# A change to a kernel

A Trainium2 kernel in raw Bass. Each change is traced through the code before it is run; then its result is given, and at the end why.

## The inputs

From the reference program:

~~~python
kernel_name = 'mk_seq_preln_d1_jaxref_r4_2fe606'
~~~

The reference program's inputs, by name, type and shape:

~~~text
L0_attn_hidden_states: float32 [1, 4096, 1024]
L0_attn_in_proj_w: float32 [1024, 4096]
L0_attn_conv_w: float32 [2048, 4]
L0_attn_conv_b: float32 [2048]
L0_attn_x_proj_w: float32 [96, 2048]
L0_attn_dt_proj_w: float32 [2048, 64]
L0_attn_dt_bias: float32 [2048]
L0_attn_A_log: float32 [2048, 16]
L0_attn_D_param: float32 [2048]
L0_attn_out_proj_w: float32 [1024, 2048]
L0_attn_dt_ln_w: float32 [64]
L0_attn_B_ln_w: float32 [16]
L0_attn_C_ln_w: float32 [16]
L0_ffn_q_scales: float32 [1024, 32]
L0_ffn_q_vals: int32 [1024, 32, 32]
L0_ffn_bias: float32 [1024]
~~~

## The kernel

This version passes the check below. Parts that the changes do not touch are left out, as marked.

~~~python
from contextlib import ExitStack
import concourse.bass as bass
from concourse import mybir
ALU = mybir.AluOpType
ACT = mybir.ActivationFunctionType
AX = mybir.AxisListType
F32 = mybir.dt.float32
I32 = mybir.dt.int32
ds = bass.ds
P = 128
L, H, DIN, N, R, KC = 4096, 1024, 2048, 16, 64, 4
QB = 32
T = 256
NC = L // T
TT = T // P
KH = H // P
PAIRS = DIN // (2 * P)
TILES = DIN // P
E = R + 2 * N
EO = E + 1
BC = R + 1
NQ = 4
GW = NQ * T
HALF = GW // 2
UNITS = 4 * NQ
# ... lines 26 to 31 left out
class Stages:
    def __init__(self, c):
        self.c = c
        self.parity = c % 2
        self.scan = 0 <= c < NC
        self.inproj = 0 <= c + 1 < NC
        self.outproj = 0 <= c - 1 < NC
        self.ffn = 0 <= c - 2 < NC
        self.norm1 = 0 <= c + 2 < NC
    def x_job(self, last):
        return 0 <= self.c + (2 if last else 1) < NC
    def next_scan(self, last):
        return self.inproj if last else self.scan
    def before(self, first):
        return Stages(self.c - 1) if first else self
def after(n):
    return max(n, 0) + 1
def landed(n):
    return 16 * after(n)
# ... lines 51 to 56 left out
def build_program(nc, x, win, wout, wf_codes, wf_scales, ffn_bias, xproj, dtw_in, convw_in, convb_in,
                  alog_in, dparam_in, lnw_in, out):
    ctx = ExitStack()
    with ctx:
        def sb(name, shape, dt=F32):
            return ctx.enter_context(nc.sbuf_tensor(name, shape, dt))
# ... lines 63 to 65 left out
        def sem(name):
            sems.append(ctx.enter_context(nc.semaphore(name)))
            return sems[-1]
        dma_sems = []
        def dsem(name):
            dma_sems.append(ctx.enter_context(nc.semaphore(name)))
# ... lines 72 to 77 stand in the diff
        wz = sb("wz", [P, KH, 2 * P])
        wo = sb("wo", [P, TILES, P])
        wf = sb("wf", [P, KH, P])
# ... lines 81 to 83 left out
        convw = sb("convw", [P, TILES * KC])
# ... lines 85 to 88 left out
        ident = sb("ident", [P, P])
# ... lines 90 to 92 left out
        xhist = sb("xhist", [P, TILES, KC - 1])
        xrow = sb("xrow", [P, TT, H])
        xnT = sb("xnT", [P, 2, KH, T])
        bst1 = sb("bst1", [P, TT, 12])
        mv1 = sb("mv1", [P, TT, 2])
        rstd1 = sb("rstd1", [P, TT])
        nmr1 = sb("nmr1", [P, 2, TT])
        bst2 = sb("bst2", [P, TT, 12])
# ... lines 101 to 106 stand in the diff
        ssn = sb("ssn", [P, TT, EO])
        sq = sb("sq", [P, TT, E])
        ssq = sb("ssq", [P, 6])
# ... lines 110 to 124 left out
        half = sb("half", [P, 4, HALF])
        ybuf = sb("ybuf", [P, 2 * PAIRS, 2 * T])
        x2 = sb("x2", [P, 2, TT * H])
        x2nT = sb("x2nT", [P, KH, T])
        hb = [pb(f"hb{i}", [P, UW]) for i in range(4)]
        ys = [pb("ys0", [P, 2 * T]), pb("ys1", [P, 2 * T])]
        gx = pb("gx", [P, 2 * T])
        g1 = pb("g1", [P, 2 * T])
        consts_in, xrow_in, xres_in, out_st = dsem("consts_in"), dsem("xrow_in"), dsem("xres_in"), dsem("out_st")
        wx_in, wz_in, wo_in, wf_in, dtw_in_s = dsem("wx_in"), dsem("wz_in"), dsem("wo_in"), dsem("wf_in"), dsem("dtw_in_s")
        xc_st, bc_st = dsem("xc_st"), dsem("bc_st")
        xc_in = [dsem(f"xc_in{i}") for i in range(2)]
# ... lines 137 to 147 stand in the diff
        sp_act, exps, first_decays = sem("sp_act"), sem("exps"), sem("first_decays")
        dx0, dx1, kept = sem("dx0"), sem("dx1"), sem("kept")
        rms_sq, rms_ln, rms_r, rms_ready, ss_evac = (sem("rms_sq"), sem("rms_ln"), sem("rms_r"), sem("rms_ready"),
                                                     sem("ss_evac"))
        l1_ln, l1_r, l1_nm, l1_ready, l1_evac = (sem("l1_ln"), sem("l1_r"), sem("l1_nm"), sem("l1_ready"),
                                                 sem("l1_evac"))
# ... lines 154 to 166 stand in the diff
            def _(sp):
                for s in sems:
                    sp.sem_inc(s, 1)
                for s in dma_sems:
                    sp.sem_inc(s, 16)
        x_rows = x.rearrange("(c t p) h -> c p t h", p=P, t=TT)
        out_rows = out.rearrange("(c t p) h -> c p t h", p=P, t=TT)
# ... lines 174 to 179 stand in the diff
                                                                          (3, 2))]
        wo_thirds = [flat[5], flat[4][:, 0:TILES * P], flat[4][:, TILES * P:2 * TILES * P]]
        wo_home = [wo_thirds[j % 3] for j in range(PAIRS)]
        def pair_weights(q):
            return wo[:].rearrange("p (k a) b -> p k (a b)", k=KH) if q < PAIRS and q % 2 else wx[:]
# ... lines 185 to 188 left out
        def pair_bank(q):
            return hb[0] if q < PAIRS and q % 2 else gx
# ... lines 191 to 194 left out
        def _(sp):
            def load_pair(q):
# ... lines 197 to 199 left out
                sp.dma_start(pair_weights(q), win[q % PAIRS].rearrange("p (a b) -> p a b", a=KH)).then_inc(done, 16)
            def start_scales(b):
                sp.dma_start(codes, wf_codes[b]).then_inc(codes_in, 16)
                for r in range(P // QB):
                    sp.dma_start(scales[r * QB:(r + 1) * QB, :],
                                 wf_scales[b, r:r + 1, :].to_broadcast([QB, KH * P])).then_inc(scales_in, 16)
# ... lines 206 to 211 stand in the diff
                load_pair(1)
                for dst, src in ((xprojw[:].rearrange("p a b -> p (a b)"), xproj), (a_neg[:], alog_in),
                                 (convw[:], convw_in), (convb[:], convb_in), (dparam[:], dparam_in),
                                 (biasb[:], ffn_bias.partition_broadcast(P))):
                    sp.dma_start(dst, src).then_inc(consts_in, 16)
                sp.wait_ge(zeroed, after(8))
                sp.dma_start(lnw[0:R, :], lnw_in[0:R, :]).then_inc(consts_in, 16)
                sp.dma_start(lnw[BC:EO, :], lnw_in[R:E, :]).then_inc(consts_in, 16)
# ... lines 220 to 222 left out
            sp.dma_start(wz[:].rearrange("p a b -> p (a b)"), win[PAIRS]).then_inc(wz_in, 16)
            for q in range(2, PAIRS + 1):
                load_pair(q)
# ... lines 226 to 236 stand in the diff
                sp.wait_ge(ss_evac, after(chunk + 1))
                sp.dma_start(bc_dram[chunk], ssmT[BC:EO, :]).then_inc(bc_st, 16)
                sp.dma_start(b0_dram[chunk].unsqueeze(1), ssmT[BC:BC + N, 0:1]).then_inc(bc_st, 16)
                sp.wait_ge(bc_st, landed(2 * (chunk + 1)))
                sp.dma_start(b0[:, chunk % 2, :], b0_dram[chunk].partition_broadcast(P)).then_inc(b0_in, 16)
            def load_b(chunk, q):
                if chunk > 0:
                    sp.wait_ge(dbxs, after(8 * (chunk * PAIRS - 1) + NQ + q + 1))
                sp.dma_start(bb[:, NQ * q:NQ * (q + 1), :].rearrange("p n t -> p (n t)"),
                             bc_dram[chunk, NQ * q:NQ * (q + 1), :].rearrange("n t -> (n t)")
                             .partition_broadcast(P)).then_inc(bb_in[q], 16)
            def load_c(chunk, q):
                if chunk > 0:
                    sp.wait_ge(hcs, after(UNITS * (chunk * PAIRS - 1) + 2 * (NQ + q) + 2))
                sp.dma_start(cb[:, NQ * q:NQ * (q + 1), :].rearrange("p n t -> p (n t)"),
                             bc_dram[chunk, N + NQ * q:N + NQ * (q + 1), :].rearrange("n t -> (n t)")
                             .partition_broadcast(P)).then_inc(cb_in[q], 16)
            bc_rows(0)
            for q in range(NQ):
# ... lines 256 to 260 left out
            def iteration(st, c):
                if not st.inproj:
                    sp.wait_ge(xc_st, landed(NC * PAIRS))
                def step(j):
                    S = c * PAIRS + j
                    first, pre, last = j == 0, j == PAIRS - 2, j == PAIRS - 1
                    zz = st.next_scan(last)
                    nx = Stages(c + 1) if last else st
                    nx_last = j == PAIRS - 2
                    jn = 0 if last else j + 1
                    j_x = 0 if nx_last else 1 if last else j + 2
                    if first and st.before(first).ffn:
                        sp.wait_ge(f_add, after(PAIRS * (c - 2)))
                        sp.dma_start(out_rows[c - 3], x2_rows(1 - st.parity)).then_inc(out_st, 16)
                    if first and st.outproj:
                        sp.wait_ge(out_st, landed(c - 2))
# ... lines 277 to 281 left out
                    if st.ffn:
                        sp.wait_ge(wf_st, landed(KH))
                        sp.wait_ge(f_mm, after(S - 2 * PAIRS))
                        sp.dma_start(wf[:].rearrange("p a b -> p (a b)"), wf_dram[j]).then_inc(wf_in, 16)
                    if first and st.norm1:
# ... lines 287 to 289 left out
                    if nx.x_job(nx_last):
                        load_pair(S + PAIRS + 2)
                    if last and st.inproj:
# ... lines 293 to 296 left out
                    if nx.outproj:
                        sp.wait_ge(o_mm, after(S - PAIRS + 1))
                        sp.dma_start(wo[:].rearrange("p a b -> p (a b)"), wout[jn]).then_inc(wo_in, 16)
                    if nx.next_scan(nx_last):
                        sp.wait_ge(dt_mm, after(S + 2))
                        sp.dma_start(dtw[:], dtw_in[j_x]).then_inc(dtw_in_s, 16)
                    if last and st.inproj:
# ... lines 304 to 309 stand in the diff
                steps(c, step)
            iterations(iteration)
            LAST = NC * PAIRS
# ... lines 313 to 316 left out
            def store_columns(chunk, half):
                h = slice(half * H // 2, (half + 1) * H // 2)
                sp.wait_ge(f_add, after(PAIRS * chunk + (half + 1) * PAIRS // 2))
                sp.dma_start(out_rows[chunk][:, :, h], x2_rows(chunk % 2)[:, :, h]).then_inc(out_st, 16)
            sp.wait_ge(x_mm, after(LAST))
            sp.wait_ge(z_mm, after(LAST))
            for j in range(1, 5):
                load_wf(j)
            sp.wait_ge(hcs, after(UNITS * (LAST - 1) + 12))
            load_wo(1)
            sp.wait_ge(f_mm, after(LAST - 2 * PAIRS))
            load_wf(0)
            sp.wait_ge(f_add, after(LAST - 2 * PAIRS))
            sp.dma_start(out_rows[NC - 3], x2_rows((NC - 3) % 2)).then_inc(out_st, 16)
            sp.wait_ge(out_st, landed(NC - 2))
            sp.dma_start(x2_rows((NC - 1) % 2), x_rows[NC - 1]).then_inc(xres_in, 16)
            sp.wait_ge(dbxs, after(8 * LAST))
            sp.wait_ge(hcs, after(UNITS * LAST))
# ... lines 335 to 337 left out
            for j in range(3, PAIRS):
                sp.wait_ge(o_mm, after(LAST - PAIRS + j - 2))
                load_wo(j)
            for half in range(2):
                store_columns(NC - 2, half)
            for half in range(2):
                store_columns(NC - 1, half)
            sp.wait_ge(out_st, landed(NC + 2))
        @block.gpsimd
        def _(pool):
            nc.gpsimd.memset(ident[:], 0.0).then_inc(id_zero, 1)
            nc.gpsimd.memset(eps_ln[:], EPS_LN).then_inc(zeroed, 1)
            nc.gpsimd.memset(eps_rms[:], EPS_RMS).then_inc(zeroed, 1)
            nc.gpsimd.memset(hstate[:], 0.0).then_inc(zeroed, 1)
            nc.gpsimd.memset(xhist[:], 0.0).then_inc(zeroed, 1)
            nc.gpsimd.memset(ssn[:], 1.0).then_inc(zeroed, 1)
            nc.gpsimd.memset(dt[:], FAR).then_inc(zeroed, 1)
            nc.gpsimd.memset(dtx[:], 1.0).then_inc(zeroed, 1)
            nc.gpsimd.memset(lnw[:], 1.0).then_inc(zeroed, 1)
# ... lines 357 to 362 stand in the diff
                nc.gpsimd.tensor_tensor(bb[:, lo:hi, 0], carried[:, a * N + lo:a * N + hi], inflow0[:, a, lo:hi],
                                        ALU.add).then_inc(b_first, 1)
            def group_of_b(S, k, chunk):
                a, q = divmod(k, NQ)
                fresh = S % PAIRS == 0 and a == 0
                pool.wait_ge(bb_in[q], landed(chunk + 1))
# ... lines 369 to 371 left out
                if fresh:
                    replace_first(a, NQ * q, NQ * (q + 1))
# ... lines 374 to 378 left out
                pool.wait_ge(scans, after(UNITS * S + 2 * k - 2))
                if k == 0:
                    pool.wait_ge(dtx_ready, after(S + 1))
                nc.gpsimd.tensor_tensor(
                    dbx[:, k % 2, :].rearrange("p (n t) -> p n t", n=NQ),
                    dtx[:, S % 2, a, :].unsqueeze(1).to_broadcast([P, NQ, T]),
                    bb[:, NQ * q:NQ * (q + 1), :], ALU.mult).then_inc(dbxs, 1)
# ... lines 386 to 391 stand in the diff
                pool.wait_ge(l2_ready, after(2 * (chunk + 1)))
                pool.wait_ge(consts_in, landed(8))
                w = H // 4
                rows = x2_rows(chunk % 2)[:, :, i * w:(i + 1) * w]
                nc.gpsimd.tensor_tensor(rows, rows, biasb[:, i * w:(i + 1) * w].unsqueeze(1).to_broadcast([P, TT, w]),
                                        ALU.add).then_inc(bias_add, 1)
            def inflow_of(S):
                chunk, j = divmod(S, PAIRS)
                pool.wait_ge(sp_act, after(S + 1))
                pool.wait_ge(xc_in[S % 2], landed(S // 2 + 1))
                nc.gpsimd.tensor_tensor(dtx0[:], dt0[:, S % 2, :], xcs[:, S % 2, 0:2 * T:T], ALU.mult
                                        ).then_inc(dtx0_ready, 1)
                pool.wait_ge(dbxs, after(8 * (S - 1)))
                nc.gpsimd.tensor_tensor(dtx[:, S % 2, :, 1:T], dt[:, S % 2, :, 1:T],
                                        xcs[:, S % 2, :].rearrange("p (a t) -> p a t", a=2)[:, :, 1:T], ALU.mult
                                        ).then_inc(dtx_ready, 1)
            def carry_of(S):
                chunk, j = divmod(S, PAIRS)
                pool.wait_ge(dtx0_ready, after(S + 1))
                pool.wait_ge(b0_in, landed(chunk + 1))
                pool.wait_ge(b_first, after(first_inflows(S)))
                nc.gpsimd.tensor_tensor(inflow0[:], dtx0[:].unsqueeze(2).to_broadcast([P, 2, N]),
                                        b0[:, chunk % 2, :].unsqueeze(1).to_broadcast([P, 2, N]), ALU.mult
# ... lines 415 to 417 left out
                nc.gpsimd.tensor_tensor(carried[:], decay0[:], hstate[:, 2 * j * N:2 * (j + 1) * N], ALU.mult
                                        ).then_inc(carry, 1)
            def iteration(st, c):
                def step(j):
                    S = c * PAIRS + j
                    first, pre, last = j == 0, j == PAIRS - 2, j == PAIRS - 1
                    zz = st.next_scan(last)
                    for k in range(1, 8):
# ... lines 426 to 430 left out
                        elif not (first and c == 0):
                            group_sum(S - 1, 7)
                        if k == 5 and j % 2 == 0 and st.ffn:
# ... lines 434 to 446 left out
                    add_bias(chunk, i)
        @block.tensor
        def _(pe):
# ... lines 450 to 458 stand in the diff
                    kk = 4 * (i % 2) + m
                    mm = nc.tensor.transpose(bank[:, m * P:(m + 1) * P], rows[:, i // 2, kk * P:(kk + 1) * P], ident[:])
                mm.then_inc(done, 1)
            def pair_in_proj(q, a):
                chunk = q // PAIRS
                if a == 0:
                    done, count = pair_weights_in(q)
                    pe.wait_ge(done, landed(count))
                    pe.wait_ge(l1_evac, after(4 * (chunk + 1)))
# ... lines 468 to 476 stand in the diff
                    for a in range(2):
                        mm = nc.tensor.matmul(ys[1][:, tt * E:(tt + 1) * E],
                                              xcn[:, a * T + tt * P:a * T + (tt + 1) * P],
                                              xprojw[:, 2 * (q % PAIRS) + a, :], start=(a == 0), stop=(a == 1))
                mm.then_inc(xp_mm, 1)
            def pair_z(q, a):
                if a == 1:
                    pe.wait_ge(wz_in, landed(q + 1))
                for kk in range(KH):
                    mm = nc.tensor.matmul(ys[0][:, a * T:(a + 1) * T], wz[:, kk, a * P:(a + 1) * P],
                                          xnT[:, q // PAIRS % 2, kk, :], start=(kk == 0), stop=(kk == KH - 1))
                if a == 0:
                    mm.then_inc(z_mm, 1)
            def pair_dt(q):
                pe.wait_ge(dtw_in_s, landed(q + 1))
                pe.wait_ge(ss_evac, after(q // PAIRS + 1))
                for a in (1, 0):
                    mm = nc.tensor.matmul(ys[1][:, a * T:(a + 1) * T], dtw[:, a * P:(a + 1) * P],
                                          ssmT[0:BC, :], start=True, stop=True)
                mm.then_inc(dt_mm, 1)
            def chunk_ss(chunk):
                pe.wait_ge(rms_ready, after(chunk + 1))
                for tt in range(TT):
                    mm = nc.tensor.transpose(ys[1][0:EO, tt * P:(tt + 1) * P], ssn[:, tt, :], ident[:])
                mm.then_inc(ss_tr, 1)
            pe.wait_ge(id_ready, after(1))
            pe.wait_ge(l1_ready, after(2))
            for i, bank in enumerate((gx, hb[0], hb[1], hb[2])):
# ... lines 505 to 510 left out
            for i, bank in enumerate((hb[1], hb[2], hb[3], ys[0])):
# ... lines 512 to 529 left out
            def iteration(st, c):
                def step(j):
                    S = c * PAIRS + j
                    first, pre, last = j == 0, j == PAIRS - 2, j == PAIRS - 1
                    zz = st.next_scan(last)
                    was = st.before(first)
# ... lines 536 to 540 left out
                    def ffn():
                        if not was.ffn:
                            return
                        pe.wait_ge(wf_in, landed(S - 2 * PAIRS))
                        pe.wait_ge(l2_evac, after(4 * (c - 2 if first else c - 1)))
                        if was.outproj:
# ... lines 547 to 549 left out
                        for tt in range(TT):
                            for kk in range(KH):
                                mm = nc.tensor.matmul(g1[:, tt * P:(tt + 1) * P], x2nT[:, kk, tt * P:(tt + 1) * P],
                                                      wf[:, kk, :], start=(kk == 0), stop=(kk == KH - 1))
                        mm.then_inc(f_mm, 1)
                    def late_group(k):
                        if was.scan and not (first and c == 0):
                            group_sum(S - 1, k)
                    def group(k):
                        if not st.scan:
# ... lines 560 to 562 left out
                        if k == NQ:
                            pe.wait_ge(dx1, after(S + 1))
                        group_sum(S, k)
                    def x_proj():
                        if st.inproj:
                            if was.scan and not (first and c == 0):
                                pe.wait_ge(y_ready, after(2 * S))
# ... lines 570 to 572 left out
                    def norm2(i):
                        if not (first and st.ffn):
# ... lines 575 to 580 left out
                        transposes(xrow, i, gx, l2_tr)
                    def norm1(i):
                        if not (last and st.norm1):
# ... lines 584 to 589 left out
                        transposes(xrow, i, gx, l1_tr)
                    def x_in_proj(a):
                        if not st.x_job(last):
                            return
                        if a == 0 and first and st.ffn:
                            pe.wait_ge(l2_evac, after(4 * (c - 1)))
                        pair_in_proj(S + PAIRS + 1, a)
                    def z_in_proj(a):
                        if not zz:
                            return
                        if a == 1:
                            pe.wait_ge(y_ready, after(2 * S + 1))
                        pair_z(S + 1, a)
                    def out_proj(part):
                        if not st.outproj:
                            return
                        if part == 0:
                            pe.wait_ge(wo_in, landed(PAIRS // 2 + S - PAIRS + 1))
                            if first:
                                pe.wait_ge(y_ready, after(2 * c * PAIRS))
                            if was.ffn:
# ... lines 611 to 613 left out
                        for kt in range(part * TILES // 4, (part + 1) * TILES // 4):
                            for tt in range(TT):
                                mm = nc.tensor.matmul(g1[:, tt * P:(tt + 1) * P],
                                                      ybuf[:, (1 - st.parity) * PAIRS + kt // 2,
                                                           (kt % 2) * T + tt * P:(kt % 2) * T + (tt + 1) * P],
                                                      wo[:, kt, :], start=(kt == 0 and tt == 0),
                                                      stop=(kt == TILES - 1), skip_group_check=True)
                        if part == 3:
                            mm.then_inc(o_mm, 1)
                    def dt_proj():
# ... lines 624 to 627 left out
                        else:
                            pe.wait_ge(y_ready, after(2 * S))
                        pair_dt(S + 1)
# ... lines 631 to 636 stand in the diff
                    if last and st.norm1:
                        norm1(0)
                        x_proj()
                        out_proj(0)
                        norm1(1)
                        group(0)
                        norm1(2)
                        out_proj(1)
                        norm1(3)
# ... lines 646 to 654 left out
                    elif first and st.ffn:
# ... lines 656 to 671 left out
                    else:
# ... lines 673 to 678 left out
                        ss_transpose()
                        x_in_proj(1)
                        group(2)
# ... lines 682 to 690 stand in the diff
            iterations(iteration)
            LAST = NC * PAIRS
            def ffn_block(chunk, j):
                k = chunk * PAIRS + j
                pe.wait_ge(wf_end[j], landed(1))
                pe.wait_ge(l2_evac, after(4 * (chunk + 1)))
                pe.wait_ge(f_add, after(k - 1 if j else k))
                bank = (g1, gx)[j % 2]
                w = wf_home[j].rearrange("p (k b) -> p k b", k=KH)
                for tt in range(TT):
                    for kk in range(KH):
                        mm = nc.tensor.matmul(bank[:, tt * P:(tt + 1) * P], x2nT[:, kk, tt * P:(tt + 1) * P],
                                              w[:, kk, :], start=(kk == 0), stop=(kk == KH - 1))
                mm.then_inc(f_mm, 1)
            def out_block(j):
                k = LAST - PAIRS + j
                if j == 0:
                    pe.wait_ge(wo_in, landed(PAIRS // 2 + k + 1))
                    pe.wait_ge(y_ready, after(2 * LAST))
                else:
                    pe.wait_ge(wo_end[j], landed(1))
                    pe.wait_ge(o_add, after(k - 1))
                w = wo_home[j].rearrange("p (k b) -> p k b", k=TILES)
                for tt in range(TT):
                    for kt in range(TILES):
                        mm = nc.tensor.matmul(hb[j % 2][:, tt * P:(tt + 1) * P],
                                              ybuf[:, (NC - 1) % 2 * PAIRS + kt // 2,
                                                   (kt % 2) * T + tt * P:(kt % 2) * T + (tt + 1) * P],
                                              w[:, kt, :], start=(kt == 0), stop=(kt == TILES - 1))
                mm.then_inc(o_mm, 1)
            pe.wait_ge(wf_in, landed(LAST - 2 * PAIRS))
            pe.wait_ge(o_add, after(LAST - PAIRS))
            for tt in range(TT):
                for kk in range(KH):
                    mm = nc.tensor.matmul(g1[:, tt * P:(tt + 1) * P], x2nT[:, kk, tt * P:(tt + 1) * P],
                                          wf[:, kk, :], start=(kk == 0), stop=(kk == KH - 1))
            mm.then_inc(f_mm, 1)
            group_sum(LAST - 1, 6)
            pe.wait_ge(l2_ready, after(2 * (NC - 1)))
            pe.wait_ge(sx_act, after(LAST))
            pe.wait_ge(y_ready, after(2 * LAST - 1))
            for i in range(4):
                if i >= 2:
                    pe.wait_ge(l2_evac, after(4 * (NC - 2) + i - 1))
                if i == 3:
                    group_sum(LAST - 1, 7)
                transposes(xrow, i, (gx, ys[0])[i % 2], l2_tr)
# ... lines 738 to 748 left out
        def _(act):
            nc.scalar.preload_act_table_set(BASE)
            act.wait_ge(zeroed, after(8))
# ... lines 752 to 772 left out
            def norm2_rows(chunk, tt):
                norm_row(tt, xrow[:, tt, :], x2_rows(chunk % 2)[:, tt, :], rstd2, nmr2, l2_ready)
            def norm_evac(dst, n, i, bank, tr, evac):
# ... lines 776 to 785 stand in the diff
                g = bank[:].rearrange("p (a t) -> p a t", a=2)
                nc.scalar.copy(xpre[:, :, KC - 1:], g)
                nc.scalar.copy(xhist[:, ds(2 * jq, 2), :], g[:, :, T - KC + 1:T]).then_inc(x_evac, 1)
                act.wait_ge(x_evac, after(q + 1))
                for a in range(2):
                    ins = nc.scalar.activation(bank[:, a * T:(a + 1) * T], bank[:, a * T:(a + 1) * T], ACT.Identity,
                                               bias=convb[:, ds(2 * jq + a, 1)],
# ... lines 793 to 799 stand in the diff
            def pair_store(q):
                act.wait_ge(sx_act, after(q + 1))
                act.dma_start(xc_dram[q], xcn[:]).then_inc(xc_st, 16)
# ... lines 803 to 822 left out
            def chunk_ss_out(chunk):
                act.wait_ge(ss_tr, after(chunk + 1))
                act.wait_ge(dt_mm, after(chunk * PAIRS))
                act.wait_ge(bc_st, landed(2 * chunk))
                nc.scalar.activation(ssmT[:], ys[1][0:EO, 0:T], ACT.Identity, scale=lnw[:]).then_inc(ss_evac, 1)
            def pair_softplus(q):
# ... lines 829 to 832 left out
                nc.scalar.activation(dt0[:, q % 2, :], ys[1][:, 0:2 * T:T], ACT.Softplus)
                nc.scalar.activation(dt[:, q % 2, :, 1:T], ys[1][:].rearrange("p (a t) -> p a t", a=2)[:, :, 1:T],
# ... lines 835 to 848 left out
            for i, bank in enumerate((gx, hb[0], hb[1], hb[2])):
                norm_evac(xnT[:, 0], 0, i, bank, l1_tr, l1_evac)
            act.wait_ge(consts_in, landed(8))
# ... lines 852 to 856 left out
            for q in range(PAIRS):
                pair_taps(q)
                if q == 1:
                    for i, bank in enumerate((hb[1], hb[2], hb[3], ys[0])):
                        norm_evac(xnT[:, 1], 4, i, bank, l1_tr, l1_evac)
# ... lines 862 to 870 left out
            def iteration(st, c):
                def step(j):
                    S = c * PAIRS + j
                    first, pre, last = j == 0, j == PAIRS - 2, j == PAIRS - 1
                    SX = S + PAIRS + 1
# ... lines 876 to 879 left out
                    def unit(u):
# ... lines 881 to 887 left out
                        if S > 0 or u >= 4:
                            act.wait_ge(hcs, after(UNITS * S + u - 3))
# ... lines 890 to 897 left out
                    def silus():
                        nc.scalar.preload_act_table_set(SILU)
                        act.wait_ge(z_mm, after(S + 1))
                        act.wait_ge(y_ready, after(2 * (S - 1)))
                        nc.scalar.activation(gate[:, j % 2, :], ys[0][:], ACT.Silu).then_inc(sz_act, 1)
# ... lines 903 to 907 left out
                    def skip_term(a, done):
                        act.wait_ge(xc_in[S % 2], landed(S // 2 + 1))
# ... lines 910 to 914 left out
                    def x_taps():
                        if st.x_job(last):
                            pair_taps(SX)
# ... lines 918 to 923 left out
                    def second_skip_term():
# ... lines 925 to 928 left out
                        else:
                            act.wait_ge(y_ready, after(2 * S))
# ... lines 931 to 936 left out
                    def norm1(i):
# ... lines 938 to 963 left out
                    edge = first and st.ffn or last and st.norm1
# ... lines 965 to 1010 left out
            LAST = NC * PAIRS
# ... lines 1012 to 1016 left out
            act.wait_ge(f_mm, after(LAST - 2 * PAIRS))
# ... lines 1018 to 1023 left out
            act.wait_ge(f_mm, after(LAST - PAIRS))
# ... lines 1025 to 1027 left out
        def _(dve):
# ... lines 1029 to 1033 left out
            def norm1_piece(chunk, i):
                tt, h = divmod(i, 2)
                dve.wait_ge(xrow_in, landed(chunk + 1))
# ... lines 1037 to 1044 left out
            def pair_conv(q):
                jq, bank = q % PAIRS, pair_bank(q)
                dve.wait_ge(tap0, after(q + 1))
                for i in range(6):
                    tap, a = KC - 2 - i // 2, i % 2
                    if i >= 2:
                        dve.wait_ge(conv, after(6 * q + i - 1))
                    nc.vector.scalar_tensor_tensor(
                        bank[:, a * T:(a + 1) * T], xpre[:, a, tap:tap + T],
                        convw[:, ds((2 * jq + a) * KC + tap, 1)], bank[:, a * T:(a + 1) * T],
                        ALU.mult, ALU.add).then_inc(conv, 1)
            def pair_ss(q):
                dve.wait_ge(xp_mm, after(q + 1))
                src = ys[1][:, 0:TT * E].rearrange("p (t e) -> p t e", t=TT)
                if q % PAIRS == 0:
                    dve.wait_ge(rms_ready, after(q // PAIRS))
                    nc.vector.tensor_scalar(ssm[:], src, 1.0, None, ALU.mult).then_inc(xp_add, 1)
                else:
                    dve.wait_ge(xp_add, after(q))
                    nc.vector.tensor_tensor(ssm[:], src, ssm[:], ALU.add).then_inc(xp_add, 1)
            def chunk_sums(chunk):
                dve.wait_ge(rms_sq, after(chunk + 1))
                nc.vector.tensor_reduce(ssq[:, 0:2], sq[:, :, 0:R], AX.X, ALU.add).then_inc(rms_red, 1)
                nc.vector.tensor_reduce(ssq[:, 2:6].rearrange("p (t g) -> p t g", t=TT),
                                        sq[:, :, R:E].rearrange("p t (g n) -> p t g n", g=2), AX.X, ALU.add
                                        ).then_inc(rms_red, 1)
            def dequantise(b):
                dve.wait_ge(codes_in, landed(b + 1))
                dve.wait_ge(wf_st, landed(b))
                nc.vector.tensor_scalar(dequant, codes, -ZERO_POINT, None, ALU.add).then_inc(deq_a, 1)
                dve.wait_ge(deq_a, after(b + 1))
                dve.wait_ge(scales_in, landed(4 * (b + 1)))
                nc.vector.tensor_tensor(dequant, dequant, scales, ALU.mult).then_inc(deq_b, 1)
            def block_add(chunk, col, bank, done):
                blk = x2_rows(chunk % 2)[:, :, ds(col * P, P)]
                nc.vector.tensor_tensor(blk, bank[:, 0:TT * P].rearrange("p (t h) -> p t h", t=TT), blk, ALU.add
# ... lines 1081 to 1088 left out
            def times_c(SU, u):
                k, w = divmod(u, 2)
                q = k % NQ
                dve.wait_ge(scans, after(UNITS * SU + u + 1))
                if w == 0:
                    dve.wait_ge(cb_in[q], landed(SU // PAIRS + 1))
                    dve.wait_ge(halves, after(8 * SU + k - 1))
                n = NQ * q + 2 * w
# ... lines 1097 to 1106 stand in the diff
                    ys[a][:, 0:T], gate[:, SP % 2, a * T:(a + 1) * T], ALU.mult).then_inc(y_ready, 1)
            norm1_stats(0)
            dve.wait_ge(a_exp, after(1))
            nc.vector.tensor_scalar(a_neg[:], a_neg[:], -1.0, -LEAST_A, ALU.mult, ALU.min).then_inc(a_ready, 1)
            dve.wait_ge(l1_nm, after(1))
            norm1_stats(1)
            dve.wait_ge(zeroed, after(8))
            pair_conv(0)
            pair_conv(1)
            for q in range(2, PAIRS):
                pair_ss(q - 2)
                dequantise(q - 2)
                pair_conv(q)
# ... lines 1120 to 1122 left out
            chunk_sums(0)
            dequantise(PAIRS - 1)
            def iteration(st, c):
# ... lines 1126 to 1132 stand in the diff
                    def scan(u):
                        if not st.scan:
                            return
                        a, v = divmod(u, UNITS // 2)
                        k, w = divmod(u, 2)
                        if w == 0:
                            dve.wait_ge(dbxs, after(8 * S + k + 1))
                        dve.wait_ge(exps, after(UNITS * S + u + 1))
                        h = hb[u % 4]
                        nc.vector.tensor_tensor_scan(h[:], h[:], dbx[:, k % 2, w * UW:(w + 1) * UW], 0.0, ALU.mult,
                                                     ALU.add).then_inc(scans, 1)
                    def product(u):
                        if st.scan:
                            times_c(S, u)
# ... lines 1147 to 1158 stand in the diff
                        dve.wait_ge(bias_add, after((S - 1 - 2 * PAIRS) // 2 + 1))
                        dve.wait_ge(f_mm, after(S - 2 * PAIRS))
                        if first:
# ... lines 1162 to 1164 left out
                    def add_out():
                        if not st.outproj:
                            return
                        dve.wait_ge(xres_in, landed(c))
# ... lines 1169 to 1173 left out
                    def rms_sums():
                        if last and st.inproj:
                            chunk_sums(c + 1)
                    def norm_stats():
                        if st.norm1 and 1 <= j <= 4:
                            norm1_piece(c + 2, j - 1)
                        if st.norm1 and j == 5:
                            norm1_aggregate(c + 2)
                        if st.outproj and j in (5, 6):
                            norm2_piece(c - 1, j - 5, 0)
                        if st.outproj and last:
# ... lines 1185 to 1191 stand in the diff
                    product(0)
                    if S == 0:
                        pair_conv(PAIRS)
# ... lines 1195 to 1202 stand in the diff
                    scan(5)
                    product(4)
                    add_x_proj()
                    scan(6)
                    product(5)
                    rms_sums()
                    scan(7)
                    product(6)
                    scan(8)
                    product(7)
                    scan(9)
                    product(8)
# ... lines 1215 to 1237 stand in the diff
            iterations(iteration)
            LAST = NC * PAIRS
            def last_ffn(chunk, j):
                dve.wait_ge(bias_add, after(4 * chunk + j // 2 + 1))
                dve.wait_ge(f_mm, after(chunk * PAIRS + j + 1))
                block_add(chunk, j, (g1, gx)[j % 2], f_add)
            times_c(LAST - 1, UNITS - 1)
# ... lines 1245 to 1250 stand in the diff
            for j in range(PAIRS):
                dve.wait_ge(o_mm, after(LAST - PAIRS + j + 1))
                block_add(NC - 1, j, hb[j % 2], o_add)
# ... lines 1254 to 1262 left out
def _lay_out(inputs):
# ... lines 1264 to 1269 left out
    w = arr("L0_attn_in_proj_w").reshape(KH, P, 2 * PAIRS, 2 * P)
    wo = arr("L0_attn_out_proj_w").reshape(KH, P, TILES, P)
    codes = arr("L0_ffn_q_vals").reshape(KH, P, KH, P)
    scales = arr("L0_ffn_q_scales").reshape(KH, P, KH, P // QB)
    laid = {
        "x": arr("L0_attn_hidden_states").reshape(L, H),
        "win": w.transpose(2, 1, 0, 3).reshape(2 * PAIRS, P, KH * 2 * P),
        "wout": wo.transpose(0, 3, 2, 1).reshape(KH, P, TILES * P),
        "wf_codes": codes.transpose(0, 3, 2, 1).reshape(KH, P, KH * P),
        "wf_scales": scales.transpose(0, 3, 2, 1).reshape(KH, P // QB, KH * P),
# ... lines 1280 to 1290 left out
def kernel(**inputs):
# ... lines 1292 to 1296 left out
    args = [nc.dram_tensor(f"in_{k}", v.shape, mybir.dt.from_np(v.dtype), kind="ExternalInput").ap()
            for k, v in laid.items()]
    out = nc.dram_tensor("out_0", (L, H), F32, kind="ExternalOutput").ap()
# ... lines 1300 to 1302 left out
~~~

## The check

Each version is built for the chip and then run in the instruction-level simulator with its race detector on. The run must end, and the outputs must be finite and agree with the reference within bounds. A version can fail by a data race, a semaphore race, a deadlock, NaN or inf, wrong values, a read of memory that it has not written, or a refusal by the build. The simulator fills memory that was never written with NaN and refuses most reads of bytes that still belong to an earlier tile.

## Change 1, to the kernel above

~~~diff
--- before.py
+++ after.py
@@ -72,6 +72,7 @@
             return dma_sems[-1]
         xc_dram = nc.dram_tensor("xc_scratch", (NC * PAIRS, P, 2 * T), F32, kind="Internal").ap()
         wf_dram = nc.dram_tensor("wf_scratch", (KH, P, KH * P), F32, kind="Internal").ap()
+        wt_dram = nc.dram_tensor("wt_scratch", (PAIRS, P, 2 * (KC - 1) * P), F32, kind="Internal").ap()
         bc_dram = nc.dram_tensor("bc_scratch", (NC, 2 * N, T), F32, kind="Internal").ap()
         b0_dram = nc.dram_tensor("b0_scratch", (NC, N), F32, kind="Internal").ap()
         wx = sb("wx", [P, KH, 2 * P])
@@ -101,6 +102,7 @@
         mv2 = sb("mv2", [P, TT, 2])
         rstd2 = sb("rstd2", [P, TT])
         nmr2 = sb("nmr2", [P, 2, TT])
+        wt = sb("wt", [P, 2, KC - 1, P])
         xpre = sb("xpre", [P, 2, T + KC - 1])
         xcn = sb("xcn", [P, 2 * T])
         ssm = sb("ssm", [P, TT, E])
@@ -137,11 +139,13 @@
         bb_in = [dsem(f"bb_in{q}") for q in range(NQ)]
         cb_in = [dsem(f"cb_in{q}") for q in range(NQ)]
         b0_in = dsem("b0_in")
+        wt_st, wt_in = dsem("wt_st"), dsem("wt_in")
         codes_in, scales_in, wf_st = dsem("codes_in"), dsem("scales_in"), dsem("wf_st")
         wf_end = [dsem(f"wf_end{j}") for j in range(PAIRS)]
         wo_end = [dsem(f"wo_end{j}") for j in range(PAIRS)]
         x_mm, z_mm, o_mm, f_mm, xp_mm, dt_mm = (sem("x_mm"), sem("z_mm"), sem("o_mm"), sem("f_mm"),
                                                 sem("xp_mm"), sem("dt_mm"))
+        taps_mm = sem("taps_mm")
         ss_tr, l1_tr, l2_tr, sum_mm = sem("ss_tr"), sem("l1_tr"), sem("l2_tr"), sem("sum_mm")
         hist_read, x_evac, tap0, sx_act, sz_act = (sem("hist_read"), sem("x_evac"), sem("tap0"), sem("sx_act"),
                                                    sem("sz_act"))
@@ -154,13 +158,14 @@
         l2_ln, l2_r, l2_nm, l2_ready, l2_evac = (sem("l2_ln"), sem("l2_r"), sem("l2_nm"), sem("l2_ready"),
                                                  sem("l2_evac"))
         a_exp = sem("a_exp")
-        conv, scans, hcs, y_ready = sem("conv"), sem("scans"), sem("hcs"), sem("y_ready")
+        conv, scans, hcs, y_ready, summed = (sem("conv"), sem("scans"), sem("hcs"), sem("y_ready"),
+                                             sem("summed"))
         xp_add, o_add, f_add = sem("xp_add"), sem("o_add"), sem("f_add")
         rms_red, l1_dve, l1_stats, l2_dve, l2_stats = (sem("rms_red"), sem("l1_dve"), sem("l1_stats"),
                                                                 sem("l2_dve"), sem("l2_stats"))
         deq_a, deq_b, a_ready = sem("deq_a"), sem("deq_b"), sem("a_ready")
         dbxs, halves, dtx_ready, bias_add = sem("dbxs"), sem("halves"), sem("dtx_ready"), sem("bias_add")
-        id_zero, id_ready, zeroed = sem("id_zero"), sem("id_ready"), sem("zeroed")
+        id_zero, id_ready, zeroed, wt_made = sem("id_zero"), sem("id_ready"), sem("zeroed"), sem("wt_made")
         dtx0_ready, inflow, carry, b_first = sem("dtx0_ready"), sem("inflow"), sem("carry"), sem("b_first")
         with nc.Block() as first_units:
             @first_units.sync
@@ -174,6 +179,9 @@
         codes = ybuf[:, 0:2, :].rearrange("p a t -> p (a t)").bitcast(I32)
         scales = ybuf[:, 2:4, :].rearrange("p a t -> p (a t)")
         dequant = ybuf[:, 4:6, :].rearrange("p a t -> p (a t)")
+        def made_weights(b):
+            place = 6 + 2 * (b % 5)
+            return ybuf[:, place:place + 2, :].rearrange("p a t -> p (a t)")[:, 0:2 * (KC - 1) * P]
         flat = [t[:].rearrange("p a b -> p (a b)") for t in (wf, wx, wz, bb, cb, wo)]
         wf_home = [flat[0][:, 0:KH * P]]
         wf_home += [flat[i][:, m * KH * P:(m + 1) * KH * P] for i, m in ((1, 0), (1, 1), (2, 0), (2, 1), (3, 0), (3, 1),
@@ -206,6 +214,14 @@
             def store_scaled(b):
                 sp.wait_ge(deq_b, after(b + 1))
                 sp.dma_start(wf_dram[b], dequant).then_inc(wf_st, 16)
+            def store_taps(b):
+                sp.wait_ge(wt_made, after(b + 1))
+                sp.wait_ge(wt_st, landed(b))
+                sp.dma_start(wt_dram[b], made_weights(b)).then_inc(wt_st, 16)
+            def load_taps(q):
+                if q > PAIRS + 1:
+                    sp.wait_ge(taps_mm, after(q - PAIRS - 1))
+                sp.dma_start(wt[:].rearrange("p a k b -> p (a k b)"), wt_dram[q % PAIRS]).then_inc(wt_in, 16)
             with nc.allow_non_contiguous_dma(reason="short rows of small weights, once"):
                 sp.dma_start(xrow[:], x_rows[0]).then_inc(xrow_in, 16)
                 load_pair(0)
@@ -226,11 +242,15 @@
                 if q > 2:
                     store_scaled(q - 3)
                 start_scales(q - 2)
+                store_taps(q - 2)
             sp.wait_ge(xc_st, landed(1))
             sp.dma_start(xcs[:, 0, :], xc_dram[0]).then_inc(xc_in[0], 16)
             store_scaled(PAIRS - 2)
             start_scales(PAIRS - 1)
             store_scaled(PAIRS - 1)
+            store_taps(PAIRS - 1)
+            sp.wait_ge(wt_st, landed(PAIRS))
+            load_taps(PAIRS + 1)
             sp.wait_ge(z_mm, after(1))
             sp.dma_start(wz[:].rearrange("p a b -> p (a b)"), win[PAIRS + 1]).then_inc(wz_in, 16)
             def bc_rows(chunk):
@@ -304,6 +324,8 @@
                         for q in range(2, NQ):
                             load_b(c + 1, q)
                             load_c(c + 1, q)
+                    if nx.x_job(nx_last):
+                        load_taps(S + PAIRS + 2)
                     if nx.next_scan(nx_last):
                         sp.wait_ge(z_mm, after(S + 2))
                         sp.dma_start(wz[:].rearrange("p a b -> p (a b)"), win[j_x + PAIRS]).then_inc(wz_in, 16)
@@ -357,6 +379,16 @@
             pool.wait_ge(id_zero, after(1))
             nc.gpsimd.affine_select(out=ident[:], in_=ident[:], compare_op=ALU.not_equal, fill=1.0, base=0,
                                     pattern=[[-1, P]], channel_multiplier=1).then_inc(id_ready, 1)
+            pool.wait_ge(id_ready, after(1))
+            pool.wait_ge(consts_in, landed(8))
+            for b in range(PAIRS):
+                if b >= 5:
+                    pool.wait_ge(wt_st, landed(b - 4))
+                nc.gpsimd.tensor_tensor(
+                    made_weights(b).rearrange("p (a k b) -> p a k b", a=2, k=KC - 1),
+                    ident[:].unsqueeze(1).unsqueeze(1).to_broadcast([P, 2, KC - 1, P]),
+                    convw[:, 2 * b * KC:2 * (b + 1) * KC].rearrange("p (a k) -> p a k", a=2)[:, :, 0:KC - 1]
+                    .unsqueeze(3).to_broadcast([P, 2, KC - 1, P]), ALU.mult).then_inc(wt_made, 1)
             def first_inflows(S):
                 return 2 * S + 3 * ((S + PAIRS - 1) // PAIRS)
             def replace_first(a, lo, hi):
@@ -386,6 +418,8 @@
             def group_sum(S, k):
                 pool.wait_ge(hcs, after(UNITS * S + 2 * k + 2))
                 pool.wait_ge(sum_mm, after(8 * S + k - 3))
+                if k % NQ >= NQ - 2:
+                    pool.wait_ge(y_ready, after(2 * S + k // NQ))
                 nc.gpsimd.tensor_tensor(half[:, k % 4, :], hc[:, k % 2, 0:HALF], hc[:, k % 2, HALF:GW],
                                         ALU.add).then_inc(halves, 1)
             def add_bias(chunk, i):
@@ -450,9 +484,9 @@
             def group_sum(SG, k):
                 a, q = divmod(k, NQ)
                 pe.wait_ge(halves, after(8 * SG + k + 1))
-                for i in range(2):
+                for i in range(1 if q >= NQ - 2 else 2):
                     mm = nc.tensor.matmul(ys[a][:, 0:T], ident[:], half[:, k % 4, i * T:(i + 1) * T],
-                                          start=False, stop=(q == NQ - 1 and i == 1), skip_group_check=True)
+                                          start=False, stop=(q == NQ - 1), skip_group_check=True)
                 mm.then_inc(sum_mm, 1)
             def transposes(rows, i, bank, done):
                 for m in range(4):
@@ -468,9 +502,18 @@
                     pe.wait_ge(sx_act, after(q - 1 if q < PAIRS else q))
                 for kk in range(KH):
                     mm = nc.tensor.matmul(pair_bank(q)[:, a * T:(a + 1) * T], pair_weights(q)[:, kk, a * P:(a + 1) * P],
-                                          xnT[:, chunk % 2, kk, :], start=(kk == 0), stop=(kk == KH - 1))
+                                          xnT[:, chunk % 2, kk, :], start=(kk == 0 and a == 0), stop=(kk == KH - 1),
+                                          skip_group_check=True)
                 if a == 1:
                     mm.then_inc(x_mm, 1)
+            def pair_taps(q):
+                pe.wait_ge(tap0, after(q + 1))
+                pe.wait_ge(wt_in, landed(q - PAIRS))
+                for a in range(2):
+                    for tap in range(KC - 1):
+                        mm = nc.tensor.matmul(gx[:, a * T:(a + 1) * T], wt[:, a, tap, :], xpre[:, a, tap:tap + T],
+                                              start=False, stop=(tap == KC - 2), skip_group_check=True)
+                mm.then_inc(taps_mm, 1)
             def pair_proj(q):
                 pe.wait_ge(sx_act, after(q + 1))
                 for tt in range(TT):
@@ -631,6 +674,10 @@
                     def ss_transpose():
                         if last and st.inproj:
                             chunk_ss(c + 1)
+                    def x_taps():
+                        if st.x_job(last):
+                            pair_taps(S + PAIRS + 1)
+                    edge = last and st.norm1 or first and st.ffn
                     ffn()
                     late_group(6)
                     late_group(7)
@@ -682,9 +729,12 @@
                         group(3)
                         dt_proj()
                         out_proj(2)
+                        x_taps()
                         out_proj(3)
                     z_in_proj(1)
                     group(4)
+                    if edge:
+                        x_taps()
                     z_in_proj(0)
                     group(5)
                 steps(c, step)
@@ -776,10 +826,15 @@
                 act.wait_ge(tr, after(n + i + 1))
                 nc.scalar.copy(dst[:, 4 * (i % 2):4 * (i % 2) + 4, (i // 2) * P:(i // 2 + 1) * P],
                                bank[:].rearrange("p (k t) -> p k t", k=4)).then_inc(evac, 1)
+            def wait_taps(n):
+                if n <= PAIRS + 1:
+                    act.wait_ge(conv, after(6 * n))
+                else:
+                    act.wait_ge(taps_mm, after(n - PAIRS - 1))
             def pair_taps(q):
                 jq = q % PAIRS
                 act.wait_ge(x_mm, after(q + 1))
-                act.wait_ge(conv, after(6 * q))
+                wait_taps(q)
                 nc.scalar.copy(xpre[:, :, 0:KC - 1], xhist[:, ds(2 * jq, 2), :]).then_inc(hist_read, 1)
                 act.wait_ge(hist_read, after(q + 1))
                 bank = pair_bank(q)
@@ -793,7 +848,7 @@
                                                scale=convw[:, ds((2 * jq + a) * KC + KC - 1, 1)])
                 ins.then_inc(tap0, 1)
             def pair_silu(q):
-                act.wait_ge(conv, after(6 * (q + 1)))
+                wait_taps(q + 1)
                 act.wait_ge(xp_mm, after(q))
                 act.wait_ge(xc_st, landed(q))
                 nc.scalar.activation(xcn[:], pair_bank(q)[:], ACT.Silu).then_inc(sx_act, 1)
@@ -1097,10 +1152,21 @@
                 nc.vector.tensor_tensor(hc[:, k % 2, w * UW:(w + 1) * UW], hb[u % 4][:],
                                         cb[:, n:n + 2, :].rearrange("p n t -> p (n t)"), ALU.mult
                                         ).then_inc(hcs, 1)
+            def last_sums(SP, a):
+                n = 2 * (2 * SP + a)
+                for i in range(2):
+                    k = NQ * a + NQ - 2 + i
+                    dve.wait_ge(sum_mm, after(8 * SP + NQ * (a + 1)))
+                    dve.wait_ge(halves, after(8 * SP + k + 1))
+                    dve.wait_ge(summed, after(n + i))
+                    nc.vector.tensor_tensor(ys[a][:, 0:T], ys[a][:, 0:T], half[:, k % 4, T:HALF], ALU.add
+                                            ).then_inc(summed, 1)
             def y_gate(SP, a):
                 chunk, jp = divmod(SP, PAIRS)
-                dve.wait_ge(sum_mm, after(8 * SP + NQ * (a + 1)))
+                dve.wait_ge(summed, after(2 * (2 * SP + a + 1)))
                 dve.wait_ge(sz_act, after(SP + 1))
+                if SP == 0:
+                    dve.wait_ge(wt_st, landed(PAIRS))
                 dve.wait_ge(o_mm, after(PAIRS * (chunk - 1)))
                 nc.vector.tensor_tensor(
                     ybuf[:, ds(chunk % 2 * PAIRS + jp, 1), a * T:(a + 1) * T].rearrange("p a t -> p (a t)"),
@@ -1126,7 +1192,6 @@
                 def step(j):
                     S = c * PAIRS + j
                     first, pre, last = j == 0, j == PAIRS - 2, j == PAIRS - 1
-                    SX = S + PAIRS + 1
                     XS = S + PAIRS
                     jn = 0 if last else j + 1
                     was = st.before(first)
@@ -1147,12 +1212,12 @@
                     def late_product():
                         if was.scan and not (first and c == 0):
                             times_c(S - 1, UNITS - 1)
+                    def late_sum():
+                        if was.scan and not (first and c == 0):
+                            last_sums(S - 1, 1)
                     def late_y():
                         if was.scan and not (first and c == 0):
                             y_gate(S - 1, 1)
-                    def taps():
-                        if st.x_job(last):
-                            pair_conv(SX)
                     def add_ffn():
                         if not was.ffn:
                             return
@@ -1185,7 +1250,6 @@
                             norm2_piece(c - 1, 0, 1)
                             norm2_piece(c - 1, 1, 1)
                             norm2_aggregate(c - 1)
-                    edge = first and st.ffn or last and st.norm1
                     scan(0)
                     late_product()
                     scan(1)
@@ -1195,8 +1259,9 @@
                     add_ffn()
                     scan(2)
                     product(1)
+                    late_sum()
+                    scan(3)
                     late_y()
-                    scan(3)
                     product(2)
                     scan(4)
                     product(3)
@@ -1215,23 +1280,23 @@
                     scan(10)
                     product(9)
                     if not (last and st.norm1):
+                        last_sums(S, 0)
+                    scan(11)
+                    if not (last and st.norm1):
                         y_gate(S, 0)
-                    scan(11)
                     product(10)
                     scan(12)
+                    if last and st.norm1:
+                        last_sums(S, 0)
                     product(11)
                     if last and st.norm1:
                         y_gate(S, 0)
-                    if not edge:
-                        taps()
                     scan(13)
                     product(12)
                     add_out()
                     norm_stats()
                     scan(14)
                     product(13)
-                    if edge:
-                        taps()
                     scan(15)
                     product(14)
                 steps(c, step)
@@ -1245,6 +1310,7 @@
             dve.wait_ge(bias_add, after(4 * (NC - 2)))
             dve.wait_ge(f_mm, after(LAST - 2 * PAIRS))
             block_add(NC - 3, PAIRS - 1, g1, f_add)
+            last_sums(LAST - 1, 1)
             y_gate(LAST - 1, 1)
             last_ffn(NC - 2, 0)
             dve.wait_ge(xres_in, landed(NC))
~~~

### Trace

1. Hunks in order.
   - New DRAM `wt_dram` and SBUF `wt` `[P,2,3,P]` (3072 bytes per partition). New DMA semaphores `wt_st`, `wt_in`; new compute semaphores `taps_mm`, `summed`, `wt_made`.
   - `made_weights(b)` lies over `ybuf` rows from `6 + 2*(b % 5)`.
   - SP: `store_taps`, `load_taps`, and their calls in the prologue and the step.
   - Pool: eight `tensor_tensor` products into `made_weights`, and a `y_ready` wait in `group_sum`.
   - PE: `group_sum` does one matmul for q = 2, 3; `pair_in_proj` starts only at `kk == 0 and a == 0`; `pair_taps` accumulates into `gx`.
   - ACT: `wait_taps` replaces two `conv` waits.
   - DVE: `last_sums` on `ys[a]` and `half`; `y_gate` waits change; steady `taps()` is removed; `late_y` and `y_gate` move.

2. Staging. PAIRS is 8, so `ybuf` has 16 rows of 512 words. Places are 6, 8, 10, 12, 14, each two rows with 768 of 1024 words used, so the last row is 15. `codes`, `scales` and `dequant` hold rows 0 to 5, so nothing overlaps. Slot reuse: b=5 takes rows 6–7 again after `pool.wait_ge(wt_st, landed(b - 4))`, that is landed(1), store 0 complete. b=7 waits landed(3), store 2. Partial DMA increments cannot mislead, because `sp.wait_ge(wt_st, landed(b))` precedes each store and leaves one in flight.

3. Do `y_gate` writes hit rows still being stored? Chunk 0 writes rows 0–7, and rows 6 and 7 are staging. `if SP == 0: dve.wait_ge(wt_st, landed(PAIRS))` makes DVE wait for all eight stores, and later gates follow on that queue. Closed for chunk 1's rows 8–15 too.

4. The Pool product. `ident` is ordered by `id_ready`. `convw` is ordered by `consts_in` landed(8) = 144 = 16 + 8·16, and six plus two constant DMAs are printed. Operands are fp32 in SBUF with three free dims [2,3,128]; the broadcasts are zero steps on inputs only. GpSimd touches no PSUM here. `convw[:, 8b:8b+8]` split as (a k) gives index (2b+a)·KC+k, the same index `pair_conv` used. The result is a diagonal matrix of tap k.

5. Can the prologue lock? SP's `store_taps(0)` comes after the constant DMAs. The last two of those need `zeroed` after(8), whose eight Pool memsets precede the products. The loop issues tap stores 0 to 6, then `store_taps(PAIRS - 1)`. Pool b=7 needs only store 2. PE's prologue needs `ident` from Pool, already released. The cycle does not close on the printed lines.

6. `wt` counts. The first load is pair 9 with no wait, reading `wt_dram[1]` after `wt_st` landed(8). PE's first `pair_taps` is S=0, q=9, waiting `wt_in` landed(1). SP at S=0 then calls `load_taps(10)` after `taps_mm` after(1), so pair 9's matmuls have finished reading. Pair 10 waits landed(2). A middle trip, S=20: load q=30 waits after(21), which is taps of pair 29, exactly the pair of step 20. The last q is NC·PAIRS−1 = 127, and `nx.x_job(nx_last)` equals the next step's `x_job(last)` at j=6 and j=7 as well, so no load lacks a consumer.

7. Does SP stall PE through `load_taps`? At the last j of a chunk, SP first waits in `load_c(c+1, 3)` for hcs of all 16 products of S. The sixteenth is DVE's `late_product` in the next step, early and independent of that step's taps. The following wz load waits for `z_mm` after(S+2), produced by `z_in_proj(0)`, later than `x_taps` on PE. So the order taps, then z, matches on both queues.

8. Written bits in `gx`. Formerly each half began with `start`, so the second would clear the first half's bits; the Trainium skill's PSUM page says the first-matmul flag clears bits over the whole 2 KiB bank. Does the new a=1, kk=0 without start add stale data? The a=0 start cleared all 512 columns, so a=1 overwrites and sets its own bits. ACT then writes the biased last tap in place; the PSUM page says ACT writes change no bits. `pair_taps` with `start=False` therefore adds onto that data in both halves. The product is wt[p,m]·xpre[p,t] over a diagonal, i.e. w[m]·xpre[m, tap+t], as before. No transpose into `gx` can stand between the halves without destroying pair data that the earlier kernel also needed.

9. ACT and PE on `gx` and `xpre`. PE waits `tap0` after(q+1), put on ACT's final write of the bank; ACT is strict FIFO and `xpre` is finished before `x_evac`, on which ACT itself waits. In the other direction, `wait_taps(9)` waits conv after(54): nine `pair_conv` calls (0–8, the last at S == 0) of six give 54. `pair_taps(10)` and `pair_silu(9)` both wait `taps_mm` after(1), pair 9. Both the `xpre` overwrite and the silu read are ordered. PE's next in-projection waits `sx_act`.

10. Does ACT's placement deadlock with PE's `x_taps`? The non-edge branch has x_in_proj(1), group(2), group(3), dt_proj, out_proj(2), then taps; edge steps take them after group(4). ACT's step order is left out. `x_proj` stands early in the PE step and DVE's `XS = S + PAIRS` matches it, so the printed use has silu of pair S+9 needed only in step S+1. No printed wait makes ACT's tap write depend on a PE instruction behind `x_taps`.

11. Split group sum. For q = 2, 3 the matmul adds the first T columns of `half`, and DVE adds columns T:HALF = 256:512. Sum counts remain one per group. `last_sums(S,0)` uses k=2,3 (slots 2,3) after sum_mm 8S+4, so PE has left that accumulation. Its `summed` values are 4S+1, 4S+2; a=1 gives 4S+3, 4S+4. `y_gate` waits 2·(2S+a+1), the same totals. One operand is PSUM, one SBUF: legal on VectorE.

12. Can Pool overwrite `half` before DVE reads it? k=2,3 reuse k=6,7 of S−1, guarded by y_ready after(2S), set by `y_gate(S-1,1)` after `last_sums`. k=6,7 wait after(2S+1), `y_gate(S,0)`. No lock: k=2 needs DVE product 5, after `late_y`; k=6 needs product 13, after `y_gate(S,0)` even in the last-norm branch, where it follows product 11.

13. Bank conflict on `ys`? PE's `z_in_proj(1)` into ys[0] waits y_ready 2S+1, and `x_proj` into ys[1] waits y_ready 2S. ACT's second skip term waits 2S in its `else` branch. All follow `last_sums`. `late_sum` needs group 7, whose Pool sum needs `late_product`, earlier on DVE. The tail has `last_sums(LAST-1, 1)` after the last product and before its gate.

14. Space. Growth is 3 KiB; declarations left out prevent a total, and the sizes that are printed or follow from use do not show an overflow.

15. Weighing. The riskiest access is PE's accumulation into `gx` over ACT's data. It is closed by the single start at `kk == 0 and a == 0`, by `tap0`, and by `taps_mm` before silu. The residual doubt is ACT's unprinted order and the exact space total. The forecast is that the version passes.

Verdict before the run: it passes the check (chance of passing: 83 in 100).

### Result

The version passed the check. It also gave the right result on a Trainium2 chip.

## Why change 1 passed

A near version failed with a semaphore race:

~~~text
SemaphoreRace: SP (I-211) increments semaphore 122:wt_st from 32 to 48 and is not ordered after Pool (I-2712)'s wait for it >= 32, which can be met by SP (I-200) (incremented it to 32) and also by this update: on hardware the wait may pass after either.
~~~

From that version to this one:

~~~diff
--- before.py
+++ after.py
@@ -217,4 +217,5 @@
             def store_taps(b):
                 sp.wait_ge(wt_made, after(b + 1))
+                sp.wait_ge(wt_st, landed(b))
                 sp.dma_start(wt_dram[b], made_weights(b)).then_inc(wt_st, 16)
             def load_taps(q):
~~~

The weakest place is the reuse of the `ybuf` staging rows. `place = 6 + 2 * (b % 5)` gives block 5 the rows of block 0, so Pool must not overwrite rows 6 and 7 while store 0 still reads them. Its guard is `pool.wait_ge(wt_st, landed(b - 4))`, which for b=5 is `wt_st` >= 32.

That value proves store 0 landed only if no later store can supply part of it. The Trainium skill's DMA page states the rule: a DMA's 16 is the sum of engine completions, so two DMAs in flight on one semaphore can reach a count before the first has landed. The checker enforces the same rule.

In the near version `store_taps` waited only for `wt_made`. Store 1 could therefore be in flight with store 0, and the message names that: I-211 moves `wt_st` from 32 to 48 while the Pool wait for 32 may be met by I-200 or by I-211. The three ids are likely store 1, store 0 and the b=5 wait.

Here `sp.wait_ge(wt_st, landed(b))` precedes each store. Store 1 needs 32 first, store 2 needs 48, so one store is in flight at a time and each threshold has one meaning. The added wait needs only SP's own earlier stores, so it adds no cycle. No chip run of the near version is shown.

The trace in hindsight. The forecast was right. Step 2 decided it: it took the b=5 and b=7 waits, landed(1) = 32 and landed(3) = 64, and closed partial increments with the wait before each store, the very line the near version lacked. Step 10 rested on ACT's unprinted step order, step 14 on unprinted declarations, and step 8's claim that no transpose into `gx` stands between the halves was inference, since branches of the PE step are left out. The accepted build settles the space doubt, and the passing simulator and chip runs show no deadlock or wrong value from the other two.

To carry over. When a change recycles a staging buffer on intermediate values of one DMA semaphore, check for each such wait that every later DMA on that semaphore is issued either after the wait or after the DMAs that the wait counts have fully landed; otherwise a threshold can be met by a later transfer's increments.
